# A change to a kernel

A Trainium2 kernel in raw Bass. Each change is traced through the code before it is run; then its result is given, and at the end why.

## The inputs

The reference program's inputs, by name, type and shape:

~~~text
x: float32 [8, 1024, 384]
adj: float32 [8, 1024, 1024]
L0_gnn_Wq: float32 [384, 384]
L0_gnn_Wk: float32 [384, 384]
L0_gnn_Wv: float32 [384, 384]
L0_gnn_bv: float32 [384]
L0_gnn_Wo: float32 [384, 384]
L0_gnn_bo: float32 [384]
L1_gnn_Wq: float32 [384, 384]
L1_gnn_Wk: float32 [384, 384]
L1_gnn_Wv: float32 [384, 384]
L1_gnn_bv: float32 [384]
L1_gnn_Wo: float32 [384, 384]
L1_gnn_bo: float32 [384]
~~~

## The kernel

This version passes the check below. Parts that the changes do not touch are left out, as marked.

~~~python
from contextlib import ExitStack
import concourse.bass as bass
from concourse import mybir
P = 128
LAYERS, BATCH, TOKENS, HIDDEN, HEADS = 2, 8, 1024, 384, 12
HEAD = HIDDEN // HEADS
STEPS = LAYERS * BATCH
KT = HIDDEN // P
TILES = TOKENS // P
GROUP = P // HEAD
GROUPS = HEADS // GROUP
HALF = TOKENS // 2
CHUNK = 2 * GROUP
CHUNKS = GROUPS * TILES // 2
CHUNKS_OF_GROUP = CHUNKS // GROUPS
ITEMS = CHUNKS * CHUNK
ITEMS_OF_GROUP = ITEMS // GROUPS
PAIR_Q = 2 * P
RING = 3
EPS = 1e-5
SCALE = float(HIDDEN) ** -0.5
F32 = mybir.dt.float32
F32R = mybir.dt.float32r
ACT = mybir.ActivationFunctionType
ALU = mybir.AluOpType
SLOT_Q1 = 3
SLOT_K0, SLOT_K1, SLOT_Q0 = 13, 17, 21
SLOT_X = 68
SLOT_V = 2
SLOT_O = [77, 78, 85, 86, 93, 94, ITEMS + 5, ITEMS + 6]
def turns_of_frame():
    turns = [(SLOT_V + t, 2, "V", t, 0) for t in range(TILES)]
    turns += [(SLOT_X + t, 2, "X", t, 1) for t in range(TILES)]
    for g in range(GROUPS):
        turns.append((ITEMS_OF_GROUP * g + SLOT_Q1, 1, "P", 4 * g + 3, 0))
        for j, slot in enumerate((SLOT_K0, SLOT_K1, SLOT_Q0)):
            nxt = (g + 1) % GROUPS
            turns.append((ITEMS_OF_GROUP * g + slot, 2, "P", 4 * nxt + j, 0 if nxt else 1))
    for c in range(CHUNKS):
        slot = CHUNK * c + CHUNK + 2
        turns.append((slot % ITEMS, 1, "R", c, -(slot // ITEMS)))
    for t, slot in enumerate(SLOT_O):
        turns.append((slot % ITEMS, 1, "O", t, -(slot // ITEMS)))
    return sorted(turns)
TURNS = turns_of_frame()
BEFORE = sum(1 for t in TURNS if t[4] == 1) - sum(1 for t in TURNS if t[4] == -1)
class Frame:
    def __init__(self, pair, odd, first=0, last=0):
        self.pair, self.odd = pair, odd
        self.f = 2 * pair + odd if isinstance(pair, int) else None
        f = self.f
        self.prev = f is None or f > 0
        self.cur = f is None or 0 <= f < STEPS
        self.next = f is None or f < STEPS - 1
        self.slots = ITEMS if f is None or f < STEPS else 10
    def count(self, per_step, n):
        return self.pair * (2 * per_step) + (self.odd * per_step + n)
    def has(self, off):
        return (self.prev, self.cur, self.next)[off + 1]
    def turn(self, kind, index, off=0):
        at = next(n for n, t in enumerate(TURNS) if t[2] == kind and t[3] == index)
        frame_off = off - TURNS[at][4]
        if self.f is None:
            return self.count(len(TURNS), frame_off * len(TURNS) + BEFORE + at + 1)
        return sum(1 for f in range(-1, self.f + frame_off + 1)
                   for t in (TURNS if f < self.f + frame_off else TURNS[:at + 1]) if 0 <= f + t[4] < STEPS)
    def turns_at(self, slot, window):
        return [(k, i, off) for s, w, k, i, off in TURNS if s == slot and w == window and self.has(off)]
def wait(eng, sem, value):
    if not (isinstance(value, int) and value <= 0):
        eng.wait_ge(sem, value)
def settle(eng, fr, counter):
    if fr.f is None:
        eng.sem_inc(counter, 1)
def run_frames(eng, frame_program):
    frame_program(Frame(-1, 1))
    frame_program(Frame(0, 0))
    frame_program(Frame(0, 1))
    with eng.Fori(1, STEPS // 2 - 1) as pair:
        frame_program(Frame(pair, 0))
        frame_program(Frame(pair, 1))
    frame_program(Frame(STEPS // 2 - 1, 0))
    frame_program(Frame(STEPS // 2 - 1, 1))
    frame_program(Frame(STEPS // 2, 0))
def item_of(n):
    chunk = n // CHUNK
    return chunk // CHUNKS_OF_GROUP, (n % CHUNK) // 2, 2 * (chunk % CHUNKS_OF_GROUP) + n % 2
def before(n, lag):
    return (n - lag, 0) if n >= lag else (n - lag + ITEMS, -1)
def build(nc, x, adj, weights, biases, layer_consts, identity, out):
    ctx = ExitStack()
    with ctx:
        def sb(name, shape, dt=F32):
            return ctx.enter_context(nc.sbuf_tensor(name, shape, dt))
        def psum(name, shape):
            return ctx.enter_context(nc.psum_tensor(name, shape, F32))
        def sem(name):
            return ctx.enter_context(nc.semaphore(name))
        ident = sb("ident", [P, P])
        x_in = sb("x_in", [P, 2, HIDDEN])
        x_turned = sb("x_turned", [P, KT, TOKENS])
        w_qk = sb("w_qk", [P, 2, KT, HIDDEN])
        w_v = sb("w_v", [P, KT, HIDDEN])
        w_o = sb("w_o", [P, KT, HIDDEN])
        bias_v = sb("bias_v", [P, HIDDEN])
# ... lines 106 to 118 left out
        inverse_turned = sb("inverse_turned", [P, PAIR_Q])
        probs_turned = sb("probs_turned", [P, CHUNK, TILES, P])
# ... lines 121 to 129 left out
        ps_out = psum("ps_out", [P, HALF])
        ps_shared = psum("ps_shared", [P, HALF])
        ident_loaded = sem("ident_loaded")
        x_loaded = [sem(f"x_loaded{i}") for i in range(2)]
        wqk_loaded = sem("wqk_loaded")
        wv_loaded = sem("wv_loaded")
        wo_loaded = sem("wo_loaded")
# ... lines 137 to 140 left out
        shared_filled = sem("shared_filled")
        shared_drained = sem("shared_drained")
        hi_ready = sem("hi_ready")
        scores_ready = sem("scores_ready")
# ... lines 145 to 148 left out
        moved_a = sem("moved_a")
        moved_b = sem("moved_b")
        pv_ready = sem("pv_ready")
        out_moved = sem("out_moved")
        inverse_ready = sem("inverse_ready")
# ... lines 154 to 164 left out
        def _(sp):
            def sp_wait(fr, sem, value):
                wait(sp, sem, value)
                settle(sp, fr, sp_settled)
            def stack_dmas(fr, index, off):
                g, j = divmod(index, 4)
                buf = j % 2
                group = fr.count(GROUPS, GROUPS * off + g)
                sp_wait(fr, shared_drained, fr.turn("P", index, off))
                done = fr.count(ITEMS, ITEMS * off + ITEMS_OF_GROUP * g)
                sp_wait(fr, scores_ready, done - (ITEMS_OF_GROUP, ITEMS_OF_GROUP, ITEMS_OF_GROUP // 2, 0)[j])
# ... lines 176 to 187 left out
            def frame(fr, layer, next_layer):
# ... lines 189 to 192 left out
                def x_rows(off, in_layer, t):
                    return rows(out if in_layer else x, off, in_layer, t, 1, HIDDEN)
                def stored_before(off, in_layer):
                    if in_layer:
                        for s in out_stored:
                            sp_wait(fr, s, fr.count(64, 64 * (off - BATCH + 1)))
                for n in range(fr.slots):
                    if fr.cur and n == 7:
                        sp_wait(fr, shared_filled, fr.turn("O", TILES - 1, -1) if fr.prev else 0)
                        sp_wait(fr, res_ready, fr.count(TILES, 0))
                        sp.dma_start(w_o[:], weights[layer, 3].rearrange("(k p) o -> p k o", p=P))\
                            .then_inc(wo_loaded, 16)
                        sp.dma_start(bias_o[:], biases[layer, 1].partition_broadcast(P)).then_inc(wo_loaded, 16)
                    if fr.next and n == 10:
                        sp_wait(fr, shared_drained, fr.turn("V", TILES - 1) if fr.cur else 0)
                        sp.dma_start(w_v[:], weights[next_layer, 2].rearrange("(k p) o -> p k o", p=P))\
                            .then_inc(wv_loaded, 16)
                        sp.dma_start(bias_v[:], biases[next_layer, 0].partition_broadcast(P)).then_inc(wv_loaded, 16)
                    if fr.next and n == 12:
                        sp_wait(fr, shifted_ready, fr.count(ITEMS, 0))
                        sp.dma_start(consts[:, 1 - fr.odd, :], layer_consts[next_layer]).then_inc(consts_loaded, 16)
                    if fr.next and SLOT_X - 2 <= n < SLOT_X - 2 + TILES:
                        t = n - SLOT_X + 2
                        if t == 0:
                            stored_before(1, next_layer)
                        if t >= 2:
                            sp_wait(fr, shared_filled, fr.turn("X", t - 2, 1))
                        elif fr.cur:
                            sp_wait(fr, shared_filled, fr.turn("X", TILES - 2 + t, 0))
                        sp.dma_start(x_in[:, t % 2:t % 2 + 1, :], x_rows(1, next_layer, t)).then_inc(x_loaded[t % 2], 16)
                    if fr.next and n == SLOT_X:
                        if fr.cur:
                            sp_wait(fr, shared_filled, fr.turn("P", 4 * GROUPS - 1))
                        for w in range(2):
                            sp.dma_start(w_qk[:, w], weights[next_layer, w].rearrange("(k p) o -> p k o", p=P))\
                                .then_inc(wqk_loaded, 16)
                    for t, slot in enumerate(SLOT_O):
                        off = -1 if slot - 4 >= ITEMS else 0
                        if (slot - 4) % ITEMS == n and fr.has(off):
# ... lines 232 to 234 left out
                            in_layer = layer if off == 0 or fr.f != BATCH else 0
                            sp.dma_start(res[:, t % 2:t % 2 + 1, :], x_rows(off, in_layer, t)).then_inc(res_loaded[t % 2], 16)
                    for w in (1, 2):
                        for kind, index, off in fr.turns_at(n - 1, w):
                            if kind == "P":
                                stack_dmas(fr, index, off)
# ... lines 241 to 268 left out
        def _(pe):
            def project(fr, index, off):
                g, j = divmod(index, 4)
                is_key = j < 2
                if index == 0:
                    pe.wait_ge(wqk_loaded, fr.count(32, 32 * (off + 1)))
                wait(pe, shared_drained, fr.turn("P", index, off) - 1)
                for k in range(KT):
                    last = nc.tensor.matmul(ps_shared[:], w_qk[:, int(is_key), k, P * g:P * (g + 1)],
                                            x_turned[:, k, HALF * (j % 2):HALF * (j % 2 + 1)],
                                            start=(k == 0), stop=(k == KT - 1))
                last.then_inc(shared_filled, 1)
            def turn_x(fr, t, off):
                pe.wait_ge(x_loaded[t % 2], fr.count(64, 64 * off + 16 * (t // 2 + 1)))
                wait(pe, shared_drained, fr.turn("X", t, off) - 1)
                for k in range(KT):
                    last = nc.tensor.transpose(ps_shared[:, P * k:P * (k + 1)], x_in[:, t % 2, P * k:P * (k + 1)],
                                               ident[:])
                last.then_inc(shared_filled, 1)
            def make_values(fr, t):
                if t == 0:
                    pe.wait_ge(wv_loaded, fr.count(32, 32))
                wait(pe, shared_drained, fr.turn("V", t) - 1)
                for k in range(KT):
                    last = nc.tensor.matmul(ps_shared[:, 0:HIDDEN], x_turned[:, k, P * t:P * (t + 1)], w_v[:, k, :],
                                            start=(k == 0), stop=(k == KT - 1))
                last.then_inc(shared_filled, 1)
            def project_out(fr, t, off):
                if t == 0:
                    pe.wait_ge(wo_loaded, fr.count(32, 32 * (off + 1)))
                pe.wait_ge(out_moved, fr.count(CHUNKS, CHUNKS * off + 2 * CHUNKS_OF_GROUP + t // 2 + 1))
                wait(pe, shared_drained, fr.turn("O", t, off) - 1)
                for k in range(GROUPS):
                    last = nc.tensor.matmul(ps_shared[:, 0:HIDDEN], out_turned[:, k, P * t:P * (t + 1)], w_o[:, k, :],
                                            start=(k == 0), stop=(k == GROUPS - 1))
                last.then_inc(shared_filled, 1)
            def turn_inverse(fr, c, off):
                pe.wait_ge(wide_ready, fr.count(CHUNKS, CHUNKS * off + c + 1))
                wait(pe, shared_drained, fr.turn("R", c, off) - 1)
                for q in range(2):
                    last = nc.tensor.transpose(ps_shared[:, P * q:P * (q + 1)],
                                               inverse_wide[:, q].rearrange("p h d -> p (h d)"), ident[:])
                last.then_inc(shared_filled, 1)
            def scores(fr, n):
                g, h, qt = item_of(n)
                group = fr.count(GROUPS, g + 1)
                if n % ITEMS_OF_GROUP == 0:
                    for s in stacked[0:3]:
                        pe.wait_ge(s, group * (16 * 4 * GROUP))
                if n % ITEMS_OF_GROUP == ITEMS_OF_GROUP // 2:
                    pe.wait_ge(stacked[3], group * (16 * 4 * GROUP))
                wait(pe, shifted_ready, fr.count(ITEMS, n - 1))
                parity = (GROUPS * fr.odd + g) % 2
                for half in range(2):
                    last = nc.tensor.matmul(ps_scores[:, n % 2, HALF * half:HALF * (half + 1)],
                                            q_stack[:, qt // 4, h, P * (qt % 4):P * (qt % 4 + 1)],
                                            k_stack[:, parity, h, HALF * half:HALF * (half + 1)],
                                            start=True, stop=True)
                last.then_inc(scores_ready, 1)
            def turn_probs(fr, n, off):
                pe.wait_ge(probs_ready, fr.count(ITEMS, ITEMS * off + n + 1))
                for half, (moved, turned) in enumerate(((moved_a, turned_a), (moved_b, turned_b))):
                    wait(pe, moved, fr.count(ITEMS, ITEMS * off + n))
                    for k in range(TILES // 2):
                        last = nc.tensor.transpose(ps_turn[:, half, P * k:P * (k + 1)],
                                                   probs[:, n % RING, HALF * half + P * k:HALF * half + P * (k + 1)],
                                                   ident[:])
                    last.then_inc(turned, 1)
            def weighted_sum(fr, c, off):
                g = c // CHUNKS_OF_GROUP
                pe.wait_ge(moved_a, fr.count(ITEMS, ITEMS * off + CHUNK * (c + 1)))
                pe.wait_ge(moved_b, fr.count(ITEMS, ITEMS * off + CHUNK * (c + 1)))
                if c == 0:
                    pe.wait_ge(shared_drained, fr.turn("V", TILES - 1))
                wait(pe, out_moved, fr.count(CHUNKS, CHUNKS * off + c))
                for k in range(TILES):
                    for h in range(GROUP):
                        col = P * g + HEAD * h
                        last = nc.tensor.matmul(ps_out[HEAD * h:HEAD * (h + 1), 0:PAIR_Q], values[:, k, col:col + HEAD],
                                                probs_turned[:, 2 * h:2 * h + 2, k, :],
                                                start=(k == 0), stop=(k == TILES - 1))
                last.then_inc(pv_ready, 1)
            def shared_turns(fr, n, window):
                for kind, index, off in fr.turns_at(n, window):
                    if kind == "P":
                        project(fr, index, off)
                    if kind == "X":
                        turn_x(fr, index, off)
                    if kind == "V":
                        make_values(fr, index)
                    if kind == "O":
                        project_out(fr, index, off)
                    if kind == "R":
                        turn_inverse(fr, index, off)
            def frame(fr):
                for n in range(fr.slots):
                    if fr.cur:
                        scores(fr, n)
                    if n % CHUNK == 2:
                        item, off = before(n, CHUNK + 2)
                        if fr.has(off):
                            weighted_sum(fr, item // CHUNK, off)
                    shared_turns(fr, n, 1)
                    item, off = before(n, 2)
                    if fr.has(off) and (fr.cur or off == -1):
                        turn_probs(fr, item, off)
                    shared_turns(fr, n, 2)
# ... lines 376 to 378 left out
        def _(act):
            def split_hi(fr, index, off):
                j = index % 4
                group = fr.count(GROUPS, GROUPS * off + index // 4)
                act.wait_ge(shared_filled, fr.turn("P", index, off))
                wait(act, stacked[(j + 2) % 4], (group + (1 if j >= 2 else 0)) * (16 * 4 * GROUP))
                if j == 2:
                    act.wait_ge(consts_loaded, fr.count(16, 16 * (off + 1)))
                scale = 1.0 if j < 2 else consts[:, (fr.odd + off) % 2, 1:2]
                nc.scalar.activation(part_hi[:, j % 2, :], ps_shared[:], ACT.Identity, scale=scale)\
                    .then_inc(hi_ready, 1)
            def move_x(fr, t, off):
                act.wait_ge(shared_filled, fr.turn("X", t, off))
                nc.scalar.activation(x_turned[:, :, P * t:P * (t + 1)],
                                     ps_shared[:, 0:HIDDEN].rearrange("p (k c) -> p k c", k=KT), ACT.Copy)\
                    .then_inc(shared_drained, 1)
            def move_inverse(fr, c, off):
                act.wait_ge(shared_filled, fr.turn("R", c, off))
                wait(act, out_moved, fr.count(CHUNKS, CHUNKS * off + c))
                nc.scalar.activation(inverse_turned[:], ps_shared[:, 0:PAIR_Q], ACT.Copy).then_inc(shared_drained, 1)
            def exponentials(fr, n):
                c = n // CHUNK
                act.wait_ge(shifted_ready, fr.count(ITEMS, n + 1))
                if n % CHUNK == 0:
                    wait(act, wide_ready, fr.count(CHUNKS, c - 1))
                col = n % CHUNK
                nc.scalar.activation(probs[:, n % RING, :], probs[:, n % RING, :], ACT.Exp,
                                     bias=neg_max[:, c % 2, col:col + 1], scale=-1.0,
                                     accum_out=row_sum[:, c % 2, col:col + 1]).then_inc(probs_ready, 1)
            def move_turned(fr, n, off):
                act.wait_ge(turned_a, fr.count(ITEMS, ITEMS * off + n + 1))
                if n % CHUNK == 0:
                    wait(act, pv_ready, fr.count(CHUNKS, CHUNKS * off + n // CHUNK))
                nc.scalar.activation(probs_turned[:, n % CHUNK, 0:TILES // 2, :],
                                     ps_turn[:, 0, :].rearrange("p (k q) -> p k q", q=P), ACT.Copy)\
                    .then_inc(moved_a, 1)
            def shared_turns(fr, n, window):
                for kind, index, off in fr.turns_at(n, window):
                    if kind == "P":
                        split_hi(fr, index, off)
                    if kind == "X":
                        move_x(fr, index, off)
                    if kind == "R":
                        move_inverse(fr, index, off)
            def frame(fr):
                for n in range(fr.slots):
                    shared_turns(fr, n, 1)
                    item, off = before(n, 2)
                    if fr.has(off) and (fr.cur or off == -1):
                        move_turned(fr, item, off)
                    if fr.cur:
                        exponentials(fr, n)
                    shared_turns(fr, n, 2)
            run_frames(act, frame)
        @block.vector
        def _(dve):
# ... lines 435 to 451 left out
            def invert(fr, c, off):
                dve.wait_ge(probs_ready, fr.count(ITEMS, ITEMS * off + CHUNK * (c + 1)))
                wait(dve, wide_ready, fr.count(CHUNKS, CHUNKS * off + c - 1))
                nc.vector.reciprocal(inverse[:, c % 2, :], row_sum[:, c % 2, :]).then_inc(inverse_ready, 1)
# ... lines 456 to 466 left out
            def move_values(fr, t):
                if t == 0:
                    dve.wait_ge(wv_loaded, fr.count(32, 32))
                dve.wait_ge(shared_filled, fr.turn("V", t))
                nc.vector.tensor_tensor(values[:, t, :], ps_shared[:, 0:HIDDEN], bias_v[:], ALU.add)\
                    .then_inc(shared_drained, 1)
            def move_turned(fr, n, off):
                dve.wait_ge(turned_b, fr.count(ITEMS, ITEMS * off + n + 1))
                if n % CHUNK == 0:
                    wait(dve, pv_ready, fr.count(CHUNKS, CHUNKS * off + n // CHUNK))
                nc.vector.tensor_copy(probs_turned[:, n % CHUNK, TILES // 2:TILES, :],
                                      ps_turn[:, 1, :].rearrange("p (k q) -> p k q", q=P)).then_inc(moved_b, 1)
            def normalise(fr, c, off):
                g, q0 = c // CHUNKS_OF_GROUP, PAIR_Q * (c % CHUNKS_OF_GROUP)
                dve.wait_ge(pv_ready, fr.count(CHUNKS, CHUNKS * off + c + 1))
                dve.wait_ge(shared_drained, fr.turn("R", c, off))
                nc.vector.tensor_tensor(out_turned[:, g, q0:q0 + PAIR_Q], ps_out[:, 0:PAIR_Q], inverse_turned[:],
                                        ALU.mult).then_inc(out_moved, 1)
            def residual(fr, t, off):
                done = fr.count(TILES, TILES * off + t + 1)
                dve.wait_ge(shared_filled, fr.turn("O", t, off))
                dve.wait_ge(res_ready, done)
                nc.vector.tensor_tensor(res[:, t % 2, :], ps_shared[:, 0:HIDDEN], res[:, t % 2, :], ALU.add)\
                    .then_inc(shared_drained, 1)
                dve.wait_ge(shared_drained, fr.turn("O", t, off))
                nc.vector.bn_stats(stats[:, t % 2, :], res[:, t % 2, :]).then_inc(stats_step, 1)
                dve.wait_ge(stats_step, done)
                settle(dve, fr, dve_settled)
                nc.vector.bn_aggr(mean_var[:, t % 2, :], stats[:, t % 2, :]).then_inc(stats_ready, 1)
            def shared_turns(fr, n, window):
                for kind, index, off in fr.turns_at(n, window):
                    if kind == "P":
                        split_lo(fr, index, off)
                    if kind == "V":
                        move_values(fr, index)
                    if kind == "O":
                        residual(fr, index, off)
            def frame(fr):
                for n in range(fr.slots):
                    if fr.cur:
                        shift(fr, n)
                    item, off = before(n, CHUNK + 1)
                    if n % CHUNK == 1 and fr.has(off) and (fr.cur or off == -1):
                        invert(fr, item // CHUNK, off)
                    shared_turns(fr, n, 1)
                    item, off = before(n, 2)
                    if fr.has(off) and (fr.cur or off == -1):
                        move_turned(fr, item, off)
                    item, off = before(n, CHUNK + 2)
                    if n % CHUNK == 2 and fr.has(off) and (fr.cur or off == -1):
                        normalise(fr, item // CHUNK, off)
                    shared_turns(fr, n, 2)
            run_frames(dve, frame)
        @block.gpsimd
        def _(pool):
            GUARD_STEPS, NORM_STEPS = 5, 3
            def widen(fr, c, off):
# ... lines 524 to 538 left out
                nc.gpsimd.tensor_tensor(keep, ones, inverse[:, c % 2, :], ALU.mult).then_inc(guard_step, 1)
                pool.wait_ge(guard_step, base + 5)
                if c > 0:
                    wait(pool, shared_filled, fr.turn("R", c - 1, off))
                elif fr.prev:
                    wait(pool, shared_filled, fr.turn("R", CHUNKS - 1, off - 1))
# ... lines 545 to 569 left out
            def frame(fr):
                for n in range(fr.slots):
                    item, off = before(n, CHUNK + 1)
                    if n % CHUNK == 1 and fr.has(off) and (fr.cur or off == -1):
                        widen(fr, item // CHUNK, off)
                    for t, slot in enumerate(SLOT_O):
                        for at, program in ((slot - 2, add_bias), (slot + 1, layernorm)):
                            if at % ITEMS == n and fr.has(-(at // ITEMS)):
                                program(fr, t, -(at // ITEMS))
# ... lines 579 to 583 left out
def kernel(x, adj, L0_gnn_Wq, L0_gnn_Wk, L0_gnn_Wv, L0_gnn_bv, L0_gnn_Wo, L0_gnn_bo,
# ... lines 585 to 588 left out
    weights = np.stack([np.stack([np.asarray(w).T for w in layer]) for layer in
                        ((L0_gnn_Wq, L0_gnn_Wk, L0_gnn_Wv, L0_gnn_Wo), (L1_gnn_Wq, L1_gnn_Wk, L1_gnn_Wv, L1_gnn_Wo))])
    biases = np.stack([np.stack([np.asarray(b) for b in layer]) for layer in
                       ((L0_gnn_bv, L0_gnn_bo), (L1_gnn_bv, L1_gnn_bo))])
# ... lines 593 to 597 left out
    args = [nc.dram_tensor(f"in_{n}", a.shape, mybir.dt.from_np(a.dtype), kind="ExternalInput").ap()
            for n, a in arrays.items()]
    out = nc.dram_tensor("out", (STEPS, TOKENS, HIDDEN), F32, kind="ExternalOutput").ap()
# ... lines 601 to 604 left out
~~~

## The check

Each version is built for the chip and then run in the instruction-level simulator with its race detector on. The run must end, and the outputs must be finite and agree with the reference within bounds. A version can fail by a data race, a semaphore race, a deadlock, NaN or inf, wrong values, a read of memory that it has not written, or a refusal by the build. The simulator fills memory that was never written with NaN and refuses most reads of bytes that still belong to an earlier tile.

## Change 1, to the kernel above

~~~diff
--- before.py
+++ after.py
@@ -23,27 +23,39 @@
 F32R = mybir.dt.float32r
 ACT = mybir.ActivationFunctionType
 ALU = mybir.AluOpType
-SLOT_Q1 = 3
-SLOT_K0, SLOT_K1, SLOT_Q0 = 13, 17, 21
-SLOT_X = 68
-SLOT_V = 2
-SLOT_O = [77, 78, 85, 86, 93, 94, ITEMS + 5, ITEMS + 6]
+PT_RING = 12
+PIECES = 4
+PIECE = TILES // PIECES
+SLOT_SUM = CHUNK + 2
+SLOT_NORM = SLOT_SUM + PIECES - 1
+TIMETABLE = {("V", t): [(3 + t, 2), (3 + t, 2), (4 + t, 1)] for t in range(TILES)}
+TIMETABLE |= {("X", t): [(58 + t // 2 - ITEMS, 1 + t % 2)] for t in range(TILES)}
+TIMETABLE |= {("O", t): at for t, at in enumerate((
+    [(79, 2), (80, 2), (81, 1)], [(86, 2), (87, 2), (88, 1)], [(89, 1), (89, 2), (94, 1)],
+    [(94, 2), (95, 1), (95, 2)], [(120, 1), (120, 2), (121, 1)], [(121, 2), (122, 1), (123, 1)],
+    [(126, 1), (127, 1), (127, 2)], [(128, 2), (129, 1), (129, 2)]))}
+TIMETABLE |= {("P", n): at for n, at in enumerate((
+    [(62 - ITEMS, 2), (63 - ITEMS, 2), (64 - ITEMS, 1)], [(65 - ITEMS, 1), (70 - ITEMS, 2), (71 - ITEMS, 1)],
+    [(72 - ITEMS, 1), (73 - ITEMS, 2), (78 - ITEMS, 1)], [(0, 1), (0, 2), (1, 1)],
+    [(14, 1), (14, 2), (15, 1)], [(16, 1), (17, 1), (17, 2)],
+    [(22, 1), (22, 2), (23, 1)], [(38, 1), (38, 2), (39, 1)],
+    [(41, 1), (46, 2), (47, 1)], [(48, 2), (49, 2), (54, 1)],
+    [(54, 2), (55, 2), (56, 1)], [(56, 2), (57, 1), (57, 2)]))}
+SLOT_RES = [75, 82, 86, 91, 116, 117, 124, 126]
+SLOT_BIAS = [77, 84, 88, 93, 118, 119, 125, 127]
+SLOT_W = [2, 12, 40, 58]
+TAIL = 36
 def turns_of_frame():
-    turns = [(SLOT_V + t, 2, "V", t, 0) for t in range(TILES)]
-    turns += [(SLOT_X + t, 2, "X", t, 1) for t in range(TILES)]
-    for g in range(GROUPS):
-        turns.append((ITEMS_OF_GROUP * g + SLOT_Q1, 1, "P", 4 * g + 3, 0))
-        for j, slot in enumerate((SLOT_K0, SLOT_K1, SLOT_Q0)):
-            nxt = (g + 1) % GROUPS
-            turns.append((ITEMS_OF_GROUP * g + slot, 2, "P", 4 * nxt + j, 0 if nxt else 1))
-    for c in range(CHUNKS):
-        slot = CHUNK * c + CHUNK + 2
-        turns.append((slot % ITEMS, 1, "R", c, -(slot // ITEMS)))
-    for t, slot in enumerate(SLOT_O):
-        turns.append((slot % ITEMS, 1, "O", t, -(slot // ITEMS)))
-    return sorted(turns)
+    turns = []
+    for (kind, index), pieces in TIMETABLE.items():
+        off = -(pieces[0][0] // ITEMS)
+        assert pieces[-1][0] // ITEMS == -off
+        turns.append(([(slot + ITEMS * off, window) for slot, window in pieces], kind, index, off))
+    turns.sort()
+    assert all(a[0][-1] <= b[0][0] for a, b in zip(turns, turns[1:]))
+    return turns
 TURNS = turns_of_frame()
-BEFORE = sum(1 for t in TURNS if t[4] == 1) - sum(1 for t in TURNS if t[4] == -1)
+BEFORE = sum(1 for t in TURNS if t[3] == 1) - sum(1 for t in TURNS if t[3] == -1)
 class Frame:
     def __init__(self, pair, odd, first=0, last=0):
         self.pair, self.odd = pair, odd
@@ -52,20 +64,29 @@
         self.prev = f is None or f > 0
         self.cur = f is None or 0 <= f < STEPS
         self.next = f is None or f < STEPS - 1
-        self.slots = ITEMS if f is None or f < STEPS else 10
+        self.slots = ITEMS if f is None or f < STEPS else TAIL
     def count(self, per_step, n):
         return self.pair * (2 * per_step) + (self.odd * per_step + n)
     def has(self, off):
         return (self.prev, self.cur, self.next)[off + 1]
     def turn(self, kind, index, off=0):
-        at = next(n for n, t in enumerate(TURNS) if t[2] == kind and t[3] == index)
-        frame_off = off - TURNS[at][4]
+        at = next(n for n, t in enumerate(TURNS) if t[1] == kind and t[2] == index)
+        frame_off = off - TURNS[at][3]
         if self.f is None:
             return self.count(len(TURNS), frame_off * len(TURNS) + BEFORE + at + 1)
         return sum(1 for f in range(-1, self.f + frame_off + 1)
-                   for t in (TURNS if f < self.f + frame_off else TURNS[:at + 1]) if 0 <= f + t[4] < STEPS)
+                   for t in (TURNS if f < self.f + frame_off else TURNS[:at + 1]) if 0 <= f + t[3] < STEPS)
+    def pieces_at(self, slot, window):
+        found = []
+        for pieces, kind, index, off in TURNS:
+            here = [n for n, at in enumerate(pieces) if at == (slot, window)]
+            if here and self.has(off):
+                found.append((kind, index, off, here, len(pieces)))
+        return found
     def turns_at(self, slot, window):
-        return [(k, i, off) for s, w, k, i, off in TURNS if s == slot and w == window and self.has(off)]
+        return [(k, i, off) for k, i, off, here, n in self.pieces_at(slot, window) if n - 1 in here]
+    def w_in(self, n):
+        return self.count(128, 32 * (n + 2))
 def wait(eng, sem, value):
     if not (isinstance(value, int) and value <= 0):
         eng.wait_ge(sem, value)
@@ -99,8 +120,9 @@
         ident = sb("ident", [P, P])
         x_in = sb("x_in", [P, 2, HIDDEN])
         x_turned = sb("x_turned", [P, KT, TOKENS])
-        w_qk = sb("w_qk", [P, 2, KT, HIDDEN])
-        w_v = sb("w_v", [P, KT, HIDDEN])
+        w_in = sb("w_in", [P, KT * HIDDEN])
+        w_qk = w_in[:, 0:2 * KT * P].rearrange("p (w k c) -> p w k c", w=2, k=KT)
+        w_v = w_in[:].rearrange("p (k c) -> p k c", k=KT)
         w_o = sb("w_o", [P, KT, HIDDEN])
         bias_v = sb("bias_v", [P, HIDDEN])
         bias_o = sb("bias_o", [P, HIDDEN])
@@ -117,7 +139,7 @@
         guard = sb("guard", [P, 3, CHUNK])
         inverse_wide = sb("inverse_wide", [P, 2, GROUP, HEAD])
         inverse_turned = sb("inverse_turned", [P, PAIR_Q])
-        probs_turned = sb("probs_turned", [P, CHUNK, TILES, P])
+        probs_turned = sb("probs_turned", [P, PT_RING, TILES, P])
         values = sb("values", [P, TILES, HIDDEN])
         out_turned = sb("out_turned", [P, GROUPS, TOKENS])
         res = sb("res", [P, 2, HIDDEN])
@@ -131,8 +153,7 @@
         ps_shared = psum("ps_shared", [P, HALF])
         ident_loaded = sem("ident_loaded")
         x_loaded = [sem(f"x_loaded{i}") for i in range(2)]
-        wqk_loaded = sem("wqk_loaded")
-        wv_loaded = sem("wv_loaded")
+        w_in_loaded = sem("w_in_loaded")
         wo_loaded = sem("wo_loaded")
         consts_loaded = sem("consts_loaded")
         stacked = [sem(f"stacked_{n}") for n in ("k0", "k1", "q0", "q1")]
@@ -150,6 +171,8 @@
         moved_b = sem("moved_b")
         pv_ready = sem("pv_ready")
         out_moved = sem("out_moved")
+        inverse_filled = sem("inverse_filled")
+        inverse_moved = sem("inverse_moved")
         inverse_ready = sem("inverse_ready")
         guard_step = sem("guard_step")
         wide_ready = sem("wide_ready")
@@ -197,38 +220,43 @@
                         for s in out_stored:
                             sp_wait(fr, s, fr.count(64, 64 * (off - BATCH + 1)))
                 for n in range(fr.slots):
-                    if fr.cur and n == 7:
-                        sp_wait(fr, shared_filled, fr.turn("O", TILES - 1, -1) if fr.prev else 0)
+                    if fr.cur and n == TAIL - 2:
+                        if fr.prev:
+                            sp_wait(fr, shared_filled, fr.turn("O", TILES - 1, -1))
                         sp_wait(fr, res_ready, fr.count(TILES, 0))
                         sp.dma_start(w_o[:], weights[layer, 3].rearrange("(k p) o -> p k o", p=P))\
                             .then_inc(wo_loaded, 16)
                         sp.dma_start(bias_o[:], biases[layer, 1].partition_broadcast(P)).then_inc(wo_loaded, 16)
-                    if fr.next and n == 10:
-                        sp_wait(fr, shared_drained, fr.turn("V", TILES - 1) if fr.cur else 0)
-                        sp.dma_start(w_v[:], weights[next_layer, 2].rearrange("(k p) o -> p k o", p=P))\
-                            .then_inc(wv_loaded, 16)
-                        sp.dma_start(bias_v[:], biases[next_layer, 0].partition_broadcast(P)).then_inc(wv_loaded, 16)
+                    if fr.cur and n == SLOT_W[0]:
+                        sp_wait(fr, shared_filled, fr.turn("P", 3))
+                        sp.dma_start(w_v, weights[layer, 2].rearrange("(k p) o -> p k o", p=P))\
+                            .then_inc(w_in_loaded, 16)
+                        sp.dma_start(bias_v[:], biases[layer, 0].partition_broadcast(P)).then_inc(w_in_loaded, 16)
+                    for g, slot in ((1, SLOT_W[1]), (2, SLOT_W[2]), (0, SLOT_W[3])):
+                        if n == slot and fr.has(0 if g else 1):
+                            if g:
+                                sp_wait(fr, shared_filled, fr.turn("V", TILES - 1) if g == 1 else fr.turn("P", 7))
+                            elif fr.cur:
+                                sp_wait(fr, shared_filled, fr.turn("P", 4 * GROUPS - 1))
+                            for w in range(2):
+                                src = weights[layer if g else next_layer, w].rearrange("(k p) o -> p k o", p=P)
+                                sp.dma_start(w_qk[:, w], src[:, :, P * g:P * (g + 1)]).then_inc(w_in_loaded, 16)
                     if fr.next and n == 12:
                         sp_wait(fr, shifted_ready, fr.count(ITEMS, 0))
                         sp.dma_start(consts[:, 1 - fr.odd, :], layer_consts[next_layer]).then_inc(consts_loaded, 16)
-                    if fr.next and SLOT_X - 2 <= n < SLOT_X - 2 + TILES:
-                        t = n - SLOT_X + 2
-                        if t == 0:
-                            stored_before(1, next_layer)
-                        if t >= 2:
-                            sp_wait(fr, shared_filled, fr.turn("X", t - 2, 1))
-                        elif fr.cur:
-                            sp_wait(fr, shared_filled, fr.turn("X", TILES - 2 + t, 0))
-                        sp.dma_start(x_in[:, t % 2:t % 2 + 1, :], x_rows(1, next_layer, t)).then_inc(x_loaded[t % 2], 16)
-                    if fr.next and n == SLOT_X:
-                        if fr.cur:
-                            sp_wait(fr, shared_filled, fr.turn("P", 4 * GROUPS - 1))
-                        for w in range(2):
-                            sp.dma_start(w_qk[:, w], weights[next_layer, w].rearrange("(k p) o -> p k o", p=P))\
-                                .then_inc(wqk_loaded, 16)
-                    for t, slot in enumerate(SLOT_O):
-                        off = -1 if slot - 4 >= ITEMS else 0
-                        if (slot - 4) % ITEMS == n and fr.has(off):
+                    for t in range(TILES):
+                        if fr.next and n == TIMETABLE["X", t][0][0] + ITEMS - 1:
+                            if t == 0:
+                                stored_before(1, next_layer)
+                            if t >= 2:
+                                sp_wait(fr, shared_filled, fr.turn("X", t - 2, 1))
+                            elif fr.cur:
+                                sp_wait(fr, shared_filled, fr.turn("X", TILES - 2 + t, 0))
+                            sp.dma_start(x_in[:, t % 2:t % 2 + 1, :], x_rows(1, next_layer, t))\
+                                .then_inc(x_loaded[t % 2], 16)
+                    for t, slot in enumerate(SLOT_RES):
+                        off = -(slot // ITEMS)
+                        if slot % ITEMS == n and fr.has(off):
                             if t == 0:
                                 stored_before(off, layer)
                             sp_wait(fr, out_stored[t % 2], fr.count(64, 64 * off + 16 * (t // 2)))
@@ -267,48 +295,50 @@
             frame(Frame(STEPS // 2, 0), 1, 1)
         @block.tensor
         def _(pe):
-            def project(fr, index, off):
+            def project(fr, index, off, here):
                 g, j = divmod(index, 4)
                 is_key = j < 2
-                if index == 0:
-                    pe.wait_ge(wqk_loaded, fr.count(32, 32 * (off + 1)))
-                wait(pe, shared_drained, fr.turn("P", index, off) - 1)
-                for k in range(KT):
-                    last = nc.tensor.matmul(ps_shared[:], w_qk[:, int(is_key), k, P * g:P * (g + 1)],
+                if 0 in here:
+                    if j == 0:
+                        pe.wait_ge(w_in_loaded, fr.w_in((3, 1, 2)[g]) if g else fr.count(128, 128 * off + 32))
+                    wait(pe, shared_drained, fr.turn("P", index, off) - 1)
+                for k in here:
+                    last = nc.tensor.matmul(ps_shared[:], w_qk[:, int(is_key), k, :],
                                             x_turned[:, k, HALF * (j % 2):HALF * (j % 2 + 1)],
                                             start=(k == 0), stop=(k == KT - 1))
-                last.then_inc(shared_filled, 1)
+                return last
             def turn_x(fr, t, off):
                 pe.wait_ge(x_loaded[t % 2], fr.count(64, 64 * off + 16 * (t // 2 + 1)))
                 wait(pe, shared_drained, fr.turn("X", t, off) - 1)
                 for k in range(KT):
                     last = nc.tensor.transpose(ps_shared[:, P * k:P * (k + 1)], x_in[:, t % 2, P * k:P * (k + 1)],
                                                ident[:])
-                last.then_inc(shared_filled, 1)
-            def make_values(fr, t):
-                if t == 0:
-                    pe.wait_ge(wv_loaded, fr.count(32, 32))
-                wait(pe, shared_drained, fr.turn("V", t) - 1)
-                for k in range(KT):
+                return last
+            def make_values(fr, t, here):
+                if 0 in here:
+                    if t == 0:
+                        pe.wait_ge(w_in_loaded, fr.w_in(0))
+                    wait(pe, shared_drained, fr.turn("V", t) - 1)
+                for k in here:
                     last = nc.tensor.matmul(ps_shared[:, 0:HIDDEN], x_turned[:, k, P * t:P * (t + 1)], w_v[:, k, :],
                                             start=(k == 0), stop=(k == KT - 1))
-                last.then_inc(shared_filled, 1)
-            def project_out(fr, t, off):
-                if t == 0:
-                    pe.wait_ge(wo_loaded, fr.count(32, 32 * (off + 1)))
-                pe.wait_ge(out_moved, fr.count(CHUNKS, CHUNKS * off + 2 * CHUNKS_OF_GROUP + t // 2 + 1))
-                wait(pe, shared_drained, fr.turn("O", t, off) - 1)
-                for k in range(GROUPS):
+                return last
+            def project_out(fr, t, off, here):
+                if 0 in here:
+                    if t == 0:
+                        pe.wait_ge(wo_loaded, fr.count(32, 32 * (off + 1)))
+                    pe.wait_ge(out_moved, fr.count(CHUNKS, CHUNKS * off + 2 * CHUNKS_OF_GROUP + t // 2 + 1))
+                    wait(pe, shared_drained, fr.turn("O", t, off) - 1)
+                for k in here:
                     last = nc.tensor.matmul(ps_shared[:, 0:HIDDEN], out_turned[:, k, P * t:P * (t + 1)], w_o[:, k, :],
                                             start=(k == 0), stop=(k == GROUPS - 1))
-                last.then_inc(shared_filled, 1)
+                return last
             def turn_inverse(fr, c, off):
                 pe.wait_ge(wide_ready, fr.count(CHUNKS, CHUNKS * off + c + 1))
-                wait(pe, shared_drained, fr.turn("R", c, off) - 1)
                 for q in range(2):
-                    last = nc.tensor.transpose(ps_shared[:, P * q:P * (q + 1)],
+                    last = nc.tensor.transpose(ps_out[:, PAIR_Q + P * q:PAIR_Q + P * (q + 1)],
                                                inverse_wide[:, q].rearrange("p h d -> p (h d)"), ident[:])
-                last.then_inc(shared_filled, 1)
+                last.then_inc(inverse_filled, 1)
             def scores(fr, n):
                 g, h, qt = item_of(n)
                 group = fr.count(GROUPS, g + 1)
@@ -334,40 +364,45 @@
                                                    probs[:, n % RING, HALF * half + P * k:HALF * half + P * (k + 1)],
                                                    ident[:])
                     last.then_inc(turned, 1)
-            def weighted_sum(fr, c, off):
+            def weighted_sum(fr, c, off, piece):
                 g = c // CHUNKS_OF_GROUP
-                pe.wait_ge(moved_a, fr.count(ITEMS, ITEMS * off + CHUNK * (c + 1)))
-                pe.wait_ge(moved_b, fr.count(ITEMS, ITEMS * off + CHUNK * (c + 1)))
+                if piece == 0:
+                    pe.wait_ge(moved_a, fr.count(ITEMS, ITEMS * off + CHUNK * (c + 1)))
+                    pe.wait_ge(moved_b, fr.count(ITEMS, ITEMS * off + CHUNK * (c + 1)))
+                    wait(pe, out_moved, fr.count(CHUNKS, CHUNKS * off + c))
                 if c == 0:
-                    pe.wait_ge(shared_drained, fr.turn("V", TILES - 1))
-                wait(pe, out_moved, fr.count(CHUNKS, CHUNKS * off + c))
-                for k in range(TILES):
+                    pe.wait_ge(shared_drained, fr.turn("V", PIECE * piece + PIECE - 1))
+                for k in range(PIECE * piece, PIECE * (piece + 1)):
                     for h in range(GROUP):
                         col = P * g + HEAD * h
+                        item = (CHUNK * c + 2 * h) % PT_RING
                         last = nc.tensor.matmul(ps_out[HEAD * h:HEAD * (h + 1), 0:PAIR_Q], values[:, k, col:col + HEAD],
-                                                probs_turned[:, 2 * h:2 * h + 2, k, :],
+                                                probs_turned[:, item:item + 2, k, :],
                                                 start=(k == 0), stop=(k == TILES - 1))
-                last.then_inc(pv_ready, 1)
+                if piece == PIECES - 1:
+                    last.then_inc(pv_ready, 1)
             def shared_turns(fr, n, window):
-                for kind, index, off in fr.turns_at(n, window):
+                for kind, index, off, here, pieces in fr.pieces_at(n, window):
                     if kind == "P":
-                        project(fr, index, off)
+                        last = project(fr, index, off, here)
                     if kind == "X":
-                        turn_x(fr, index, off)
+                        last = turn_x(fr, index, off)
                     if kind == "V":
-                        make_values(fr, index)
+                        last = make_values(fr, index, here)
                     if kind == "O":
-                        project_out(fr, index, off)
-                    if kind == "R":
-                        turn_inverse(fr, index, off)
+                        last = project_out(fr, index, off, here)
+                    if pieces - 1 in here:
+                        last.then_inc(shared_filled, 1)
             def frame(fr):
                 for n in range(fr.slots):
                     if fr.cur:
                         scores(fr, n)
-                    if n % CHUNK == 2:
-                        item, off = before(n, CHUNK + 2)
-                        if fr.has(off):
-                            weighted_sum(fr, item // CHUNK, off)
+                    for piece in range(PIECES):
+                        item, off = before(n, SLOT_SUM + piece)
+                        if item % CHUNK == 0 and fr.has(off) and (fr.cur or off == -1) and item < ITEMS:
+                            weighted_sum(fr, item // CHUNK, off, piece)
+                            if piece == PIECES - 1:
+                                turn_inverse(fr, item // CHUNK, off)
                     shared_turns(fr, n, 1)
                     item, off = before(n, 2)
                     if fr.has(off) and (fr.cur or off == -1):
@@ -393,9 +428,8 @@
                                      ps_shared[:, 0:HIDDEN].rearrange("p (k c) -> p k c", k=KT), ACT.Copy)\
                     .then_inc(shared_drained, 1)
             def move_inverse(fr, c, off):
-                act.wait_ge(shared_filled, fr.turn("R", c, off))
-                wait(act, out_moved, fr.count(CHUNKS, CHUNKS * off + c))
-                nc.scalar.activation(inverse_turned[:], ps_shared[:, 0:PAIR_Q], ACT.Copy).then_inc(shared_drained, 1)
+                act.wait_ge(inverse_filled, fr.count(CHUNKS, CHUNKS * off + c + 1))
+                nc.scalar.activation(inverse_turned[:], ps_out[:, PAIR_Q:2 * PAIR_Q], ACT.Copy).then_inc(inverse_moved, 1)
             def exponentials(fr, n):
                 c = n // CHUNK
                 act.wait_ge(shifted_ready, fr.count(ITEMS, n + 1))
@@ -407,9 +441,9 @@
                                      accum_out=row_sum[:, c % 2, col:col + 1]).then_inc(probs_ready, 1)
             def move_turned(fr, n, off):
                 act.wait_ge(turned_a, fr.count(ITEMS, ITEMS * off + n + 1))
-                if n % CHUNK == 0:
-                    wait(act, pv_ready, fr.count(CHUNKS, CHUNKS * off + n // CHUNK))
-                nc.scalar.activation(probs_turned[:, n % CHUNK, 0:TILES // 2, :],
+                if n % GROUP == 0:
+                    wait(act, pv_ready, fr.count(CHUNKS, CHUNKS * off + (n - PT_RING) // CHUNK + 1))
+                nc.scalar.activation(probs_turned[:, n % PT_RING, 0:TILES // 2, :],
                                      ps_turn[:, 0, :].rearrange("p (k q) -> p k q", q=P), ACT.Copy)\
                     .then_inc(moved_a, 1)
             def shared_turns(fr, n, window):
@@ -418,8 +452,6 @@
                         split_hi(fr, index, off)
                     if kind == "X":
                         move_x(fr, index, off)
-                    if kind == "R":
-                        move_inverse(fr, index, off)
             def frame(fr):
                 for n in range(fr.slots):
                     shared_turns(fr, n, 1)
@@ -428,6 +460,9 @@
                         move_turned(fr, item, off)
                     if fr.cur:
                         exponentials(fr, n)
+                    item, off = before(n, SLOT_NORM)
+                    if item % CHUNK == 0 and fr.has(off) and (fr.cur or off == -1):
+                        move_inverse(fr, item // CHUNK, off)
                     shared_turns(fr, n, 2)
             run_frames(act, frame)
         @block.vector
@@ -466,20 +501,20 @@
                 ins.then_inc(shared_drained, 1)
             def move_values(fr, t):
                 if t == 0:
-                    dve.wait_ge(wv_loaded, fr.count(32, 32))
+                    dve.wait_ge(w_in_loaded, fr.w_in(0))
                 dve.wait_ge(shared_filled, fr.turn("V", t))
                 nc.vector.tensor_tensor(values[:, t, :], ps_shared[:, 0:HIDDEN], bias_v[:], ALU.add)\
                     .then_inc(shared_drained, 1)
             def move_turned(fr, n, off):
                 dve.wait_ge(turned_b, fr.count(ITEMS, ITEMS * off + n + 1))
-                if n % CHUNK == 0:
-                    wait(dve, pv_ready, fr.count(CHUNKS, CHUNKS * off + n // CHUNK))
-                nc.vector.tensor_copy(probs_turned[:, n % CHUNK, TILES // 2:TILES, :],
+                if n % GROUP == 0:
+                    wait(dve, pv_ready, fr.count(CHUNKS, CHUNKS * off + (n - PT_RING) // CHUNK + 1))
+                nc.vector.tensor_copy(probs_turned[:, n % PT_RING, TILES // 2:TILES, :],
                                       ps_turn[:, 1, :].rearrange("p (k q) -> p k q", q=P)).then_inc(moved_b, 1)
             def normalise(fr, c, off):
                 g, q0 = c // CHUNKS_OF_GROUP, PAIR_Q * (c % CHUNKS_OF_GROUP)
                 dve.wait_ge(pv_ready, fr.count(CHUNKS, CHUNKS * off + c + 1))
-                dve.wait_ge(shared_drained, fr.turn("R", c, off))
+                dve.wait_ge(inverse_moved, fr.count(CHUNKS, CHUNKS * off + c + 1))
                 nc.vector.tensor_tensor(out_turned[:, g, q0:q0 + PAIR_Q], ps_out[:, 0:PAIR_Q], inverse_turned[:],
                                         ALU.mult).then_inc(out_moved, 1)
             def residual(fr, t, off):
@@ -512,8 +547,8 @@
                     item, off = before(n, 2)
                     if fr.has(off) and (fr.cur or off == -1):
                         move_turned(fr, item, off)
-                    item, off = before(n, CHUNK + 2)
-                    if n % CHUNK == 2 and fr.has(off) and (fr.cur or off == -1):
+                    item, off = before(n, SLOT_NORM)
+                    if item % CHUNK == 0 and fr.has(off) and (fr.cur or off == -1):
                         normalise(fr, item // CHUNK, off)
                     shared_turns(fr, n, 2)
             run_frames(dve, frame)
@@ -538,10 +573,7 @@
                 pool.wait_ge(guard_step, base + 4)
                 nc.gpsimd.tensor_tensor(keep, ones, inverse[:, c % 2, :], ALU.mult).then_inc(guard_step, 1)
                 pool.wait_ge(guard_step, base + 5)
-                if c > 0:
-                    wait(pool, shared_filled, fr.turn("R", c - 1, off))
-                elif fr.prev:
-                    wait(pool, shared_filled, fr.turn("R", CHUNKS - 1, off - 1))
+                wait(pool, inverse_filled, fr.count(CHUNKS, CHUNKS * off + c))
                 settle(pool, fr, pool_settled)
                 nc.gpsimd.tensor_copy(inverse_wide[:],
                                       keep.rearrange("p (h q) -> p q h", q=2).unsqueeze(3)
@@ -572,8 +604,8 @@
                     item, off = before(n, CHUNK + 1)
                     if n % CHUNK == 1 and fr.has(off) and (fr.cur or off == -1):
                         widen(fr, item // CHUNK, off)
-                    for t, slot in enumerate(SLOT_O):
-                        for at, program in ((slot - 2, add_bias), (slot + 1, layernorm)):
+                    for t in range(TILES):
+                        for at, program in ((SLOT_BIAS[t], add_bias), (TIMETABLE["O", t][-1][0] + 1, layernorm)):
                             if at % ITEMS == n and fr.has(-(at // ITEMS)):
                                 program(fr, t, -(at // ITEMS))
             nc.gpsimd.memset(minus_half[:], -0.5).then_inc(half_set, 1)
~~~

### Trace

1. Hunks in diff order.
- Constants: the `SLOT_*` turns become `TIMETABLE` with up to three pieces per turn. `PT_RING` = 12, `PIECES` = 4, `SLOT_SUM` = 10, `SLOT_NORM` = 13, `TAIL` = 36.
- `Frame`: tuple indices shift; `pieces_at` and `w_in` are new; `turns_at` reports a turn only at its last piece.
- `w_in` replaces `w_qk` and `w_v`, which become views of it; `probs_turned` goes from 8 to 12 slots; `w_in_loaded`, `inverse_filled` and `inverse_moved` are new.
- SP: the `w_in` weights load at slots 2, 12, 40 and 58; `x_in` loads one slot before each X turn; `res` loads follow `SLOT_RES`.
- PE: project, values and output turns are cut by `k`; the inverse transposes go to `ps_out[:, 256:512]`; the weighted sum has four pieces.
- ACT, DVE, Pool: waits follow the new semaphores, the ring reuse wait falls at `n % GROUP == 0`, and Pool follows the new slots.

2. Numbers: GROUP 4, GROUPS 3, CHUNK 8, CHUNKS 12, ITEMS 96, 32 items per group. `ps_shared` and `ps_out` are 2 KiB per partition each, one bank.

3. Do turns overlap in `ps_shared`? Sorted: P3 (0,1)–(1,1), V0 to V7 (3,2)–(11,1), P4 14, P5 16, P6 22, O4 24, O5 25, O6 30, O7 32, P7 38, P8 41–47, P9 48–54, P10 54–56, P11 (56,2)–(57,2), X0 to X7 58–61, next P0 62–64, P1 65–71, P2 72–78, O0 79 to O3 (95,2). None overlaps, and each first piece waits for the previous drain. An accumulation group spread over slots has no other `start` in its bank.

4. Do the `w_in` counts fit? Frame -1 loads group 0 at slot 58: 32. Frame 0 adds V (64), group 1 (96), group 2 (128), next group 0 (160). PE waits for 32, `w_in(0)` = 64, `w_in(1)` = 96, `w_in(2)` = 128, then 128 + 32. They agree. Overwrites wait for P3, V7, P7 and P11 filled, which are the last readers of each content. `bias_v` has its last DVE read before P3 as well, since P3 waits for prior drains.

5. Is `ps_out` shared safely? The transposes follow piece 3 on PE, and matmuls start and complete in program order, as the Trainium skill's PSUM page states. ACT waits `inverse_filled`, DVE waits `inverse_moved`, and the next piece 0 waits `out_moved`. So no two engines meet in the bank, and the transpose clears bits only after the sums are complete. The `out_moved` wait removed from `move_inverse` is implied, because `inverse_filled` for chunk c comes after piece 0's wait `out_moved >= c`. Pool's rewrite of `inverse_wide` waits for `inverse_filled >= c`.

6. Is the 12-slot ring safe? For item 8k the wait is `pv_ready >= k-1`, and items 8k-12 to 8k-9 belong to chunk k-2. For item 8k+4 it is k, for chunk k-1, whose piece 3 runs at PE slot 8k+5, before the item's transpose at 8k+6. Operand slices are even starts up to 10, so `item:item + 2` stays inside 12.

7. Does V overwrite `values` too early? V0 finishes at slot 4, while the old chunk 11 reads `values[:, 0]` in piece 0 at slot 2; V7 finishes at slot 11, after piece 3 at slot 5. New chunk 0 piece p waits for V(2p+1). No fault appears here.

8. SBUF: `w_in` saves 9216 bytes per partition, and `probs_turned` adds 16384. Some tensors are left out, so the total cannot be formed.

9. Does SP's program order still match the new P turns? `stack_dmas` prints `done = fr.count(ITEMS, ITEMS * off + ITEMS_OF_GROUP * g)` and `sp_wait(fr, scores_ready, done - (...)[j])` with offsets 32, 32, 16, 0. Its remaining lines are left out, but this wait is visible and unchanged. Frame 0:
- P3: 0, so no wait. P4, P5: 0. P6: 32 - 16 = 16, issued at SP slot 24. P7: 32, SP slot 40.
- P8, P9: 32, SP slots 48 and 55. P10: 48, SP slot 57.
- P11: g = 2, j = 3, so 64 - 0 = 64. Its last piece is (57, 2), so SP reaches it at n = 58.

Each one before P11 asks for scores PE has issued by then. P11 asks for 64, and scores item 63 is issued only at PE slot 63. Formerly `32 * 2 + SLOT_Q1` put P11 at slot 67, past that point.

10. Does SP owe PE anything between slots 58 and 63? The X loads sit at `n == TIMETABLE["X", t][0][0] + ITEMS - 1`, which is 57 + t//2: X0 and X1 at 57, X2 and X3 at 58, X4 and X5 at 59, X6 and X7 at 60. At n = 58 the X loads come before the stacking loop, so X2 and X3 go out. SP then stops at `scores_ready >= 64`, with X4 unissued.

11. Can PE reach 64 without X4? At slot 60 `frame` issues `scores(fr, 60)`, bringing `scores_ready` to at most 61. Then `shared_turns(fr, 60, 1)` calls `turn_x(fr, 4, 1)`, which first does `pe.wait_ge(x_loaded[0], 64 + 16 * 3)` = 112. Step 0 gave 64, and X0 and X2 give 32 more: 96. The sixth 16 that frame 0 lacks is the X4 load, which stands behind SP's wait.

12. Could another engine break the ring? Only `scores` on PE increments `scores_ready`, and the shown `dma_start` into `x_in` is SP's. PE waits for SP and SP for PE; reordering of weight loads on PE does not move matmuls past each other. Frame -1 has no scores and no P11, so it finishes and gives no escape. The load is printed under `fr.next`, true in frame 0, so the cycle is certain.

13. Remaining places: the drain tail of 36 slots covers O7 at (33,2), and `layernorm` at 34. Pool's bodies are partly left out. None of this is met before slot 60 of frame 0.

14. Weighing: the buffer, bank and ring orders examined close by waits on every schedule. The one fault is certain: SP at n = 58 needs 64 scores, and PE at slot 60 with 61 scores needs SP's n = 59 load. The forecast is a hang in the first full frame, before any output is stored.

Verdict before the run: it deadlocks (chance of passing: 4 in 100).

### Result

The version deadlocked.

~~~text
DeadlockException: Deadlock detected!
simulate(): machine quiescent with 22 timeline(s) still parked — deadlock:
  core 0 I-17042: parked on SemWait { wait: SyncWait { sync_type: semaphore, id: 116, ant_name: Some("shared_filled"), wait_mode: sem_ge_imm, wait_value: Some(33), wait_reg: None }, receive_overhead_ns: 8 }
  core 0 I-20666: parked on SemWait { wait: SyncWait { sync_type: semaphore, id: 123, ant_name: Some("turned_b"), wait_mode: sem_ge_imm, wait_value: Some(59), wait_reg: None }, receive_overhead_ns: 7 }
  core 0 I-25261: parked on SemWait { wait: SyncWait { sync_type: semaphore, id: 130, ant_name: Some("inverse_ready"), wait_mode: sem_ge_imm, wait_value: Some(8), wait_reg: None }, receive_overhead_ns: 35 }
[cut]
~~~

## Trying a fix

Steps 9 to 11 found it. The message's `shared_filled` 33 is X4's fill, and `turned_b` 59 is item 58 at PE slot 60. The 64-score wait protects `q_stack`, so only P11's stacking must move, past X7's load and before P0's stacking.

~~~diff
--- before.py
+++ after.py
@@ -263,7 +263,9 @@
                             in_layer = layer if off == 0 or fr.f != BATCH else 0
                             sp.dma_start(res[:, t % 2:t % 2 + 1, :], x_rows(off, in_layer, t)).then_inc(res_loaded[t % 2], 16)
+                    if fr.cur and n == 2 * ITEMS_OF_GROUP:
+                        stack_dmas(fr, 4 * GROUPS - 1, 0)
                     for w in (1, 2):
                         for kind, index, off in fr.turns_at(n - 1, w):
-                            if kind == "P":
+                            if kind == "P" and index != 4 * GROUPS - 1:
                                 stack_dmas(fr, index, off)
                     j = (n - 2 * ITEMS_OF_GROUP - CHUNK - 1) // CHUNK if n > ITEMS_OF_GROUP else -1
~~~

SP now issues X4 to X7 by n = 60 and asks for 64 scores at n = 64, which PE can supply at slot 63. P11 is still stacked before P0, before P1's split reuses its buffer and before item 80 reads `q_stack`. The counts and buffers stay as they are. The risk is a fault in slots never reached before, chiefly the output turns carried into the next frame, or in left-out lines; the printed waits there close. Chance of passing: 84 in 100.

The patched version passed the check.

The run confirms that the deadlock is gone and that no second fault shows in the simulator; the patched version was not run on a chip. The patch cures the fault: `stack_dmas` for P11 comes at n = 64, its score wait kept. It gives up no piece of the timetable. "only P11's stacking must move" is too strong: issuing X4 to X7 before that stacking would break the cycle too. No other printed P turn needs mending. That the 64-score wait protects `q_stack` is inferred, because the lines of `stack_dmas` that would write it are left out.

## Why change 1 failed

The rule comes from the code: each engine's stream meets its waits in order, so a wait must not need an event that itself needs a later instruction of the same stream. In the passing kernel `SLOT_Q1` put P11 at slot 67 and SP asked at 68, after 64 scores could be issued. A chip would hang too (not run): the Trainium skill's page on hangs lists unsatisfiable semaphore waits as a cause.

The trace in hindsight. The forecast was right, and steps 9 to 11 decided it. Step 11 is false at one count: "The sixth 16 that frame 0 lacks" should be the seventh, since 112 / 16 = 7 and 96 is already six. Step 13 is false in its last sentence: Pool's `widen`, whose body is partly left out, is met from slot 9 of frame 0 on. Step 9 used only the printed waits of the partly left out `stack_dmas`; step 12 assumed that no left-out line increments `scores_ready`. The first run did not settle the later slots that steps 3 to 7 argue about; the patched version ran through them and passed, which agrees with those steps. The build's acceptance also answers the space total that step 8 left open.

To carry over. When a timetable moves work, recompute each in-order wait at its new slot, and check that the count it asks for can be reached without any instruction that the same stream issues later.
